# A change to a kernel

A Trainium2 kernel in raw Bass. Each change is traced through the code before it is run; then its result is given, and at the end why.

## The inputs

From the reference program:

~~~python
kernel_name = 'mk_gnn_ffn_d1_gnn_r8_2e3fff'
~~~

The reference program's inputs, by name, type and shape:

~~~text
x: float32 [3125, 1024]
src: int32 [50000]
dst: int32 [50000]
L0_gnn_W: float32 [1024, 1024]
L0_gnn_att_src: float32 [4, 256]
L0_gnn_att_dst: float32 [4, 256]
L0_gnn_bias: float32 [1024]
L0_ffn_weight: float32 [1024, 1024]
L0_ffn_bias: float32 [1024]
~~~

## The kernel

This version passes the check below. Parts that the changes do not touch are left out, as marked.

~~~python
import concourse.bass as bass
from concourse import mybir
from contextlib import ExitStack
F32 = mybir.dt.float32
BF16 = mybir.dt.bfloat16
I32 = mybir.dt.int32
ALU = mybir.AluOpType
ACT = mybir.ActivationFunctionType
AX = mybir.AxisListType
P = 128
N = 3125
D = 1024
E = 50000
HEADS = 4
C = D // HEADS
KC = D // P
TILES = -(-N // P)
NP = TILES * P
LAST_ROWS = N - (TILES - 1) * P
SUB = 2
ET = -(-E // (SUB * P))
EC = ET * SUB
EP = EC * P
STEPS = -(-(ET + TILES - 1) // 4) * 4
KCOLS = 2 * P
HCOLS = 17
HBATCH = 24
HPAD = HCOLS * HBATCH
# ... lines 29 to 31 left out
GPAD = GCOLS * (GFILLS + GSLOTS)
BIG = 1e38
FAR = 1 << 20
SLOTS = 2
EPS = 1e-5
SLOPE = 0.2
QBLOCK = 32
QB = D // QBLOCK
# ... lines 40 to 43 left out
ROW_SCALE = 2.0 ** 9
class Chain:
    def __init__(self, eng, sem):
        self.eng, self.sem, self.base, self.n = eng, sem, 0, 0
    def link(self, ins):
        ins.then_inc(self.sem, 1)
        self.n += 1
        self.eng.wait_ge(self.sem, self.base + self.n)
    def enter(self, i, per):
        back = (self.base, self.n, per)
        self.base = i * per + (self.base + self.n)
        self.n = 0
        return back
    def leave(self, back, turns):
        base, n, per = back
        assert self.n == per, (self.n, per)
        self.base, self.n = base, n + per * turns
# ... lines 61 to 65 left out
    chain.link(nc.vector.tensor_reduce(out=scale, in_=blocks(src), axis=AX.X, op=ALU.max, apply_absolute_value=True))
# ... lines 67 to 71 left out
    chain.link(nc.vector.scalar_tensor_tensor(out=y, in0=step, scalar=6.0625, in1=y, op0=ALU.mult, op1=ALU.subtract))
    chain.link(nc.vector.tensor_scalar(y.bitcast(I32), y.bitcast(I32), -(1 << 18), None, ALU.bitwise_and))
    chain.link(nc.vector.scalar_tensor_tensor(out=y, in0=step, scalar=6.0, in1=y, op0=ALU.mult, op1=ALU.subtract))
    return nc.vector.tensor_tensor(out=blocks(out), in0=blocks(y), in1=spread(scale), op=ALU.mult)
SCALE_LINKS = 2
ROUND_LINKS = 5
# ... lines 78 to 82 left out
def inverse_root(nc, chain, root, value, out, tmp):
    chain.link(nc.vector.reciprocal(out, root))
    chain.link(nc.vector.tensor_scalar(tmp, out, out, value, ALU.mult, ALU.mult))
    chain.link(nc.vector.tensor_scalar(tmp, tmp, -0.5, 1.5, ALU.mult, ALU.add))
    chain.link(nc.vector.tensor_tensor(out=out, in0=out, in1=tmp, op=ALU.mult))
STAT_LINKS = 2
ROOT_LINKS = 4
def program(nc, x, src, dst, W, att_src, att_dst, gnn_bias, ffn_w, ffn_bias, out, upto=4):
    d_xnT = nc.dram_tensor("d_xnT", (TILES, P, D), F32, kind="Internal").ap()
    d_xp = nc.dram_tensor("d_xp", (NP, 2 * D), F16, kind="Internal").ap()
    d_own = nc.dram_tensor("d_own", (NP, D), F32, kind="Internal").ap()
# ... lines 94 to 97 left out
    d_segmax = nc.dram_tensor("d_segmax", (EP, HEADS), F32, kind="Internal").ap()
    d_head = nc.dram_tensor("d_head", (EP, 2 * HEADS), F32, kind="Internal").ap()
    d_num = nc.dram_tensor("d_num", (ET, SUB * P * HEADS), F32, kind="Internal").ap()
    d_tile = nc.dram_tensor("d_tile", (KCOLS,), I32, kind="Internal").ap()
    whole = ExitStack()
    def maker(ctx):
        def sb(name, shape, dt=F32):
            return ctx.enter_context(nc.sbuf_tensor(name, shape, dt))
        def ps(name, shape, dt=F32):
            return ctx.enter_context(nc.psum_tensor(name, shape, dt))
        def sem(name):
            return ctx.enter_context(nc.semaphore(name))
        return sb, ps, sem
# ... lines 111 to 117 stand in the diff
        part = lambda a, b: tables[:, a * SUB * KCOLS:b * SUB * KCOLS]
        dstT = part(0, 1)
        srcT = part(1, 2).bitcast(I32)
        numT = part(2, 6).rearrange("p (h k) -> p h k", h=HEADS)
        numT16 = part(6, 14).bitcast(F16).rearrange("p (k v b) -> p k v b", v=2 * HEADS, b=2)
        xp_scale = sb("xp_scale", [P, 1])
        xp_inverse = sb("xp_inverse", [P, 1])
        wd_scale = sb("wd_scale", [P, 1])
        wd_inverse = sb("wd_inverse", [P, 1])
        tile_row = sb("tile_row", [1, KCOLS], I32)
        wdT = sb("wdT", [P, KC, 2, D], F16)
        front = ExitStack()
        with front:
            sb, ps, sem = maker(front)
            w = sb("w", [P, KC, D])
            dst1 = sb("dst1", [P, HPAD], I32)
            src1 = sb("src1", [P, GPAD], I32)
            dfirst = sb("dfirst", [1, ET], I32)
            wf = sb("wf", [P, KC, D])
            largest = sb("largest", [P, 2])
# ... lines 138 to 143 stand in the diff
        if upto >= 3:
            back = ExitStack()
            with back:
                sb, ps, sem = maker(back)
                acc = sb("acc", [P, TILES, D])
                zsum = sb("zsum", [P, TILES, 2 * HEADS])
                aggregate(nc, maker, locals())
                if upto >= 4:
# ... lines 152 to 198 stand in the diff
        xnT_out = [sem(f"xnT_out{j}") for j in range(2)]
        lg_done = sem("lg_done")
# ... lines 201 to 353 stand in the diff
        @block.tensor
        def _(pe):
# ... lines 356 to 387 stand in the diff
                for j in range(2):
                    t = 2 * i + j
                    pe.wait_ge(lg_kept, t - 1)
                    both(t, j)
            for t in range(TILES - 3, TILES - 1):
                pe.wait_ge(lg_kept, t - 1)
                both(t, t % 2, stop=(t == HBATCH - 1))
            pe.wait_ge(lg_kept, TILES - 2)
            tile(TILES - 1, 0)
            logit(TILES - 1, 0)
def project(nc, maker, g):
    ident, logits, self_num = g["ident"], g["logits"], g["self_num"]
    srcT, dstT, numT, tile_row, wdT = (g[k] for k in ("srcT", "dstT", "numT", "tile_row", "wdT"))
    w, dst1, src1, dfirst, count, ones, upper = (g[k] for k in ("w", "dst1", "src1", "dfirst", "count", "ones", "upper"))
    d_xnT, d_xp, d_asrc, d_node, d_src, d_dst = (g[k] for k in ("d_xnT", "d_xp", "d_asrc", "d_node", "d_src", "d_dst"))
    d_segmax, d_head, d_num, d_tile, ffn_w = (g[k] for k in ("d_segmax", "d_head", "d_num", "d_tile", "ffn_w"))
    d_own, wf, largest = g["d_own"], g["wf"], g["largest"]
    numT16, xp_scale, xp_inverse, wd_scale, wd_inverse = (
        g[k] for k in ("numT16", "xp_scale", "xp_inverse", "wd_scale", "wd_inverse"))
    CH = KCOLS // P
    ctx = ExitStack()
    with ctx:
        sb, ps, sem = maker(ctx)
        xnT = [sb(f"pxnT{j}", [P, KC, P]) for j in range(3)]
# ... lines 412 to 415 left out
        scale = sb("q_scale", [P, QB])
# ... lines 417 to 429 left out
        tables, at = g["tables"], [EC * 2 * HEADS + n * CH * SUB * P for n in (0, 1, 2, 2 + HEADS)]
        head = tables[:, 0:at[0]].rearrange("p (c v) -> p c v", v=2 * HEADS)
        srow, drow, nrow = (tables[:, a:b].rearrange("p (c e) -> p c e", c=CH) for a, b in zip(at, at[1:]))
        first = sb("first", [P, 2 * HEADS])
# ... lines 434 to 450 left out
        step_i = sb("step_i", [P, CH], I32)
        ntile_i = sb("ntile_i", [P, CH], I32)
# ... lines 453 to 460 left out
        xp_ps = [ps(f"xp_ps{j}", [P, D]) for j in range(3)]
        g_ps = ps("g_ps", [P, D])
        asrc_out = sem("asrc_out")
        flat_ready = sem("flat_ready")
        flat_out = sem("flat_out")
        iotas = sem("iotas")
        idx_ready = sem("idx_ready")
        gathered = [sem(f"gathered{j}") for j in range(GSLOTS)]
        xnT_in = [sem(f"pxnT_in{j}") for j in range(3)]
# ... lines 470 to 476 stand in the diff
        powers_ready = sem("powers_ready")
        xp_low = sem("xp_low")
        wd_high = sem("wd_high")
        num_high = sem("num_high")
        num_low = sem("num_low")
        wq_ready = sem("wq_ready")
# ... lines 483 to 512 left out
        pool_turn = sem("pool_turn2")
# ... lines 514 to 516 left out
        def _(sp):
            def load(t, j):
                sp.wait_ge(xp_done, t + 1)
                sp.dma_start(xnT[j][:, :, :].rearrange("p c n -> p (c n)"),
                             d_xnT[bass.ds(t, 1), :, :].rearrange("o p n -> (o p) n")).then_inc(xnT_in[j], 16)
            def store(t, j):
                sp.wait_ge(xp_low, t + 1 + 3)
                sp.dma_start(d_xp[bass.ds(t * P, P), :], xp[j][:, :, :].rearrange("p a n -> p (a n)")).then_inc(xp_out[j], 16)
                sp.dma_start(d_own[bass.ds(t * P, P), :], own_row[j][:, :]).then_inc(xp_out[j], 16)
# ... lines 526 to 534 left out
            for j in range(3):
                sp.wait_ge(xp_out[j], 32 * len(range(j, TILES, 3)))
        @block.gpsimd
        def _(pool):
            def gather(out, table, index, signal):
                nc.gpsimd.indirect_dma_start(
                    out=out, out_offset=None, in_=table,
                    in_offset=bass.IndirectOffsetOnAxis(ap=index, axis=0)).then_inc(signal, 16)
            nc.gpsimd.dma_start(d_asrc.rearrange("(t p) h -> p t h", p=P), logits[:, :, 0:HEADS]).then_inc(asrc_out, 16)
            nc.gpsimd.iota(irow[:, :], pattern=[[1, ET]], base=0, channel_multiplier=0,
                           allow_small_or_imprecise_dtypes=True).then_inc(iotas, 1)
            nc.gpsimd.iota(kcol[:, :], pattern=[[P, CH]], base=0, channel_multiplier=1,
                           allow_small_or_imprecise_dtypes=True).then_inc(iotas, 1)
            pool.wait_ge(asrc_out, 16)
            with pool.Fori(0, GFILLS // GSLOTS) as i:
                for s in range(GSLOTS):
                    pool.wait_ge(idx_ready, i * GSLOTS + s + 1)
                    pool.sem_inc(pool_turn, 1)
# ... lines 553 to 565 left out
            nc.gpsimd.dma_start(tile_row[:, :], d_tile.unsqueeze(0)).then_inc(tile_out, 16)
# ... lines 567 to 574 left out
            for t in range(TILES):
                nc.gpsimd.indirect_dma_start(
                    out=d_head, out_offset=bass.IndirectOffsetOnAxis(ap=start_i[:, t:t + 1], axis=0),
                    in_=node[:, t, :], in_offset=None, bounds_check=EP - 1, oob_is_err=False).then_inc(scattered, 16)
            pool.wait_ge(node_out, 16)
            gather(first[:, :], d_node, dst1[:, 0:1], first_in)
            pool.wait_ge(scattered, 16 * TILES)
            nc.gpsimd.dma_start(head[:, :, :].rearrange("p c v -> p (c v)"),
                                d_head.rearrange("(p c) v -> p (c v)", c=EC)).then_inc(head_in, 16)
            pool.wait_ge(num_ready, 1)
            nc.gpsimd.dma_start(d_num.rearrange("i e -> (i e)").rearrange("(p c) -> p c", c=EC * HEADS),
# ... lines 586 to 589 left out
            pool.wait_ge(tile_out, 32)
        @block.vector
        def _(dve):
            own = Chain(dve, dve_own)
            def fill(s, column):
                nc.vector.tensor_copy(idx[s][:, :], src1[:, bass.ds(column, GCOLS)]).then_inc(idx_ready, 1)
# ... lines 596 to 601 stand in the diff
            dve.wait_ge(most_spread, 1)
            power_scale(nc, own, g_ps[:, 2 * P:2 * P + 1], low[:, 0:1], xp_scale[:, :], xp_inverse[:, :], 4)
            power_scale(nc, own, g_ps[:, 2 * P + 1:2 * P + 2], low[:, 1:2], wd_scale[:, :], wd_inverse[:, :], 13)
            nc.vector.sem_inc(powers_ready, 1)
            nc.vector.memset(zero_t[:, :], 0.0)
            nc.vector.tensor_copy(dstf[:, :], dst1[:, 0:EC])
            own.link(nc.vector.tensor_copy(srcf[:, :], src1[:, 0:EC]))
            nc.vector.sem_inc(flat_ready, 1)
            own.link(nc.vector.tensor_tensor_scan(cinc[:, :], count[:, :], zero_t[:, :], 0.0, ALU.add, ALU.add))
            nc.vector.tensor_tensor(out=cinc[:, :], in0=cinc[:, :], in1=count[:, :], op=ALU.subtract).then_inc(cexc_ready, 1)
            own.link(nc.vector.tensor_scalar(tf_i[:, :], dfirst[:, :], 7, None, ALU.logical_shift_right))
            own.link(nc.vector.tensor_copy(tf[:, :], tf_i[:, :]))
            dve.wait_ge(iotas, 2)
            nc.vector.tensor_tensor(out=tf[:, :], in0=tf[:, :], in1=irow[:, :], op=ALU.add).then_inc(tf_ready, 1)
            dve.wait_ge(cum_done, 1)
            own.link(nc.vector.tensor_scalar(has[:, :], count[:, :], 0.0, None, ALU.is_gt))
            own.link(nc.vector.tensor_tensor(out=startf[:, :], in0=g_ps[:, 0:TILES], in1=count[:, :], op=ALU.subtract))
            own.link(nc.vector.scalar_tensor_tensor(out=startf[:, :], in0=has[:, :], scalar=-float(2 * EP), in1=startf[:, :],
                                                    op0=ALU.mult, op1=ALU.add))
            own.link(nc.vector.tensor_scalar(startf[:, :], startf[:, :], float(2 * EP), None, ALU.add))
            own.link(nc.vector.tensor_scalar(lastf[:, :], g_ps[:, 0:TILES], -1.0, 0.0, ALU.add, ALU.max))
# ... lines 623 to 629 left out
            nc.vector.sem_inc(plan_read, 1)
# ... lines 631 to 636 left out
            nc.vector.sem_inc(plan_ready, 1)
# ... lines 638 to 642 left out
            def split(t, j):
                dve.wait_ge(xp_kept, t + 1 + 3)
                nc.vector.scalar_tensor_tensor(out=xp[j][:, 1, :], in0=xp_ps[j][:, :], scalar=xp_scale[:, :],
                                               in1=xp[j][:, 0, :], op0=ALU.mult, op1=ALU.subtract).then_inc(xp_low, 1)
            with dve.Fori(0, KC) as o:
                back = own.enter(o, SCALE_LINKS + 2 + ROUND_LINKS)
# ... lines 649 to 652 left out
                round_to_grid(nc, own, wq[:, :], step[:, :], scale[:, :], wq[:, :]).then_inc(wq_ready, 1)
# ... lines 654 to 662 left out
                cols = bass.ds(o * P, P)
                nc.vector.scalar_tensor_tensor(
                    out=wdT[:, :, 1, cols], in0=g_ps[:, :].rearrange("p (c n) -> p c n", n=P), scalar=wd_scale[:, :],
                    in1=wdT[:, :, 0, cols], op0=ALU.mult, op1=ALU.subtract).then_inc(wtr_kept, 1)
# ... lines 667 to 674 left out
            nc.vector.tensor_copy(ends[:, 2, :], dstf[:, EC - 1:EC].to_broadcast([P, HEADS])).then_inc(ends_ready, 1)
# ... lines 676 to 685 left out
            nc.vector.tensor_tensor(out=cin[:, 1:P], in0=carry[:, 0:P - 1], in1=joins[:, 1:P], op=ALU.add).then_inc(cin_ready, 1)
# ... lines 687 to 703 left out
            nc.vector.sem_inc(node_ready, 1)
            nc.vector.tensor_tensor(out=nself_v, in0=nself_v, in1=node[:, :, HEADS:2 * HEADS],
                                    op=ALU.subtract).then_inc(nself_ready, 1)
# ... lines 707 to 715 left out
            nc.vector.tensor_tensor(out=edge, in0=edge, in1=head[:, :, HEADS:2 * HEADS], op=ALU.subtract).then_inc(logit_ready, 1)
# ... lines 717 to 728 left out
            nc.vector.tensor_tensor(out=by_head(HEADS, 0), in0=numT[:, :, :], in1=by_head(0, 0),
                                    op=ALU.subtract).then_inc(num_low, 1)
        @block.scalar
        def _(act):
            act.sem_inc(xp_kept, 3)
            def keep(t, j, n):
                act.wait_ge(xp_done, t + 1 + 3)
                if n is not None:
                    act.wait_ge(xp_out[j], n)
                nc.scalar.activation(own_row[j][:, :], xp_ps[j][:, :], ACT.Copy)
                nc.scalar.activation(xp[j][:, 0, :], xp_ps[j][:, :], ACT.Copy, scale=xp_scale[:, :]).then_inc(xp_kept, 1)
            def keep_w(o):
                act.wait_ge(wtr_done, o + 1 + 1)
                nc.scalar.activation(wdT[:, :, 0, bass.ds(o * P, P)], g_ps[:, :].rearrange("p (c n) -> p c n", n=P),
                                     ACT.Copy, scale=wd_scale[:, :]).then_inc(wd_high, 1)
            act.wait_ge(powers_ready, 1)
            for t in range(3):
                keep(t, t, None)
            keep_w(0)
            with act.Fori(1, KC) as i:
                for j in range(3):
                    keep(3 * i + j, j, 32 * i)
                keep_w(i)
            keep(TILES - 1, 0, 32 * KC)
# ... lines 753 to 756 left out
            nc.scalar.activation(segmax[:, :, :], asrc[:, 0:EC, :], ACT.Exp).then_inc(num_ready, 1)
            act.wait_ge(steps_done, 1)
            for h in range(HEADS):
                half = slice((h % 2) * SUB * KCOLS, (h % 2 + 1) * SUB * KCOLS)
                last = nc.scalar.activation(numT[:, h, :], xp_ps[1 + h // 2][:, half], ACT.Copy, scale=NUM_SCALE)
            last.then_inc(num_high, 1)
            act.wait_ge(num_low, 1)
            nc.scalar.activation(numT[:, :, :], numT16[:, :, 0:HEADS, 0].rearrange("p k h -> p h k"), ACT.Copy)
            nc.scalar.activation(numT16[:, :, HEADS:2 * HEADS, 1], numT16[:, :, HEADS:2 * HEADS, 0], ACT.Copy)
        @block.tensor
        def _(pe):
# ... lines 768 to 773 stand in the diff
            pe.wait_ge(cexc_ready, 1)
            nc.tensor.matmul(g_ps[:, 0:TILES], upper[:, :], count[:, :], start=True, stop=False)
            nc.tensor.matmul(g_ps[:, 0:TILES], ones[:, :], cinc[:, :], start=False, stop=True).then_inc(cum_done, 1)
            pe.wait_ge(tf_ready, 1)
            nc.tensor.matmul(g_ps[:, 512:512 + ET], ones[0:1, :], tf[:, :], start=True, stop=True).then_inc(stair_done, 1)
            def tile(t, j, n):
                pe.wait_ge(xnT_in[j], n)
                pe.wait_ge(xp_low, t + 1)
                for c in range(KC):
                    for half in range(2):
                        last = nc.tensor.matmul(xp_ps[j][:, half * 512:(half + 1) * 512], xnT[j][:, c, :],
                                                w[:, c, half * 512:(half + 1) * 512], start=(c == 0), stop=(c == KC - 1))
                last.then_inc(xp_done, 1)
            pe_tiles = 3
            with pe.Fori(0, KC) as i:
# ... lines 789 to 793 left out
                for c in range(KC):
                    last = nc.tensor.transpose(g_ps[:, c * P:(c + 1) * P], wq[:, c * P:(c + 1) * P], ident[:, :])
# ... lines 796 to 798 left out
            pe.wait_ge(wtr_kept, KC + 1)
# ... lines 800 to 803 left out
            nc.tensor.transpose(g_ps[:, 512:512 + HEADS], cin[:, :], ident[0:HEADS, 0:HEADS]).then_inc(cinT_done, 1)
            pe.wait_ge(rows_ready, 1)
            pe.wait_ge(xp_low, TILES + 3)
            for c in range(CH):
                for u in range(SUB):
                    sub = slice(u * P, (u + 1) * P)
                    at = u * KCOLS + c * P
# ... lines 811 to 818 left out
def aggregate(nc, maker, g):
# ... lines 820 to 824 left out
    with ctx:
        sb, ps, sem = maker(ctx)
# ... lines 827 to 842 left out
        pool_turn = sem("pool_turn3")
        block = ctx.enter_context(nc.Block())
        flat = acc[:, :, :].rearrange("p t n -> p (t n)")
        cut = TILES * D // 2
        col = lambda table, u, k, n=1: table.rearrange("p (u k) -> p u k", u=SUB)[:, u, bass.ds(k, n)]
        @block.gpsimd
        def _(pool):
# ... lines 850 to 855 left out
            def refill(k, s):
                pool.wait_ge(idx_ready, k + 1)
                pool.wait_ge(mm_done, SUB * (k + 1))
                pool.sem_inc(pool_turn, 1)
                gather(s)
            nc.gpsimd.iota(iota16[:, :], pattern=[[1, P]], base=0, channel_multiplier=0,
                           allow_small_or_imprecise_dtypes=True).then_inc(iota_made, 1)
# ... lines 863 to 865 left out
            nc.gpsimd.memset(flat[:, cut:], 0.0).then_inc(cleared, 1)
# ... lines 867 to 870 left out
        def _(dve):
            def indices(k):
                return srcT.rearrange("p (u k) -> p u k", u=SUB)[:, :, bass.ds(k, 1)].rearrange("p u o -> p (u o)")
            def one_hots(k, j):
                dve.wait_ge(mm_done, SUB * (k + 1))
                for u in range(SUB):
                    nc.vector.tensor_scalar(hot[j][u][:, :], iota16[:, :], col(dstT, u, k), None,
                                            ALU.is_equal).then_inc(hot_ready, 1)
            def weights(k, j, s):
                for u in range(SUB):
                    dve.wait_ge(hot_ready, SUB * k + u + 1)
                    dve.wait_ge(mm_done, SUB * (k + 2) + u + 1)
                    nc.vector.tensor_tensor(
# ... lines 884 to 886 left out
                        .to_broadcast([P, HEADS, P // 2, 2]), op=ALU.mult).then_inc(low_ready, 1)
# ... lines 888 to 896 left out
            with dve.Fori(0, STEPS // TURN) as i:
                for j in range(TURN):
# ... lines 899 to 908 left out
                    nc.vector.tensor_tensor(out=s_acc, in0=sum_ps[j % 2][:, :], in1=s_acc, op=ALU.add).then_inc(added, 1)
        @block.scalar
        def _(act):
            with act.Fori(0, STEPS // TURN) as i:
                for j in range(TURN):
                    k = TURN * i + j
                    for u in range(SUB):
                        act.wait_ge(hot_ready, SUB * k + u + 1)
                        act.wait_ge(mm_done, SUB * (k + 2) + u + 1)
                        for h in range(HEADS):
                            last = nc.scalar.activation(wgt[j % 2][u][:, h, :], hot[j][u][:, :], ACT.Copy,
                                                        scale=col(numT[:, h, :], u, k))
                        last.then_inc(high_ready, 1)
        @block.tensor
        def _(pe):
            pe.sem_inc(mm_done, SUB * TURN)
            pe.sem_inc(added, 2)
# ... lines 926 to 944 left out
def finish(nc, maker, g):
    x, gnn_bias, ffn_bias, out, d_own = (g[k] for k in ("x", "gnn_bias", "ffn_bias", "out", "d_own"))
    ident, self_num, wdT, acc, zsum, tables = (g[k] for k in ("ident", "self_num", "wdT", "acc", "zsum", "tables"))
# ... lines 948 to 950 left out
    with ctx:
        sb, ps, sem = maker(ctx)
        h1 = [tables[:, j * D:(j + 1) * D] for j in range(2)]
        xn = [tables[:, j * D:(j + 1) * D] for j in range(2, 4)]
# ... lines 955 to 966 left out
        stats = sb("fstats", [P, 2, 6])
        mv = [sb(f"fmv{j}", [P, 2]) for j in range(2)]
        std = [sb(f"fstd{j}", [P, 1]) for j in range(2)]
        rstd = [sb(f"frstd{j}", [P, 1]) for j in range(2)]
        shift = [sb(f"fshift{j}", [P, 1]) for j in range(2)]
        newton = sb("fnewton", [P, 1])
        scale = [sb(f"fscale{j}", [P, QB]) for j in range(2)]
        inv = [sb(f"finv{j}", [P, QB]) for j in range(2)]
        tr_ps = [ps(f"ftr_ps{j}", [P, D]) for j in range(2)]
        mm_ps = [ps(f"fmm_ps{j}", [P, D]) for j in range(2)]
        bias_in = sem("bias_in")
        x_in = [sem(f"fx_in{j}") for j in range(2)]
# ... lines 979 to 985 left out
        var_ready = sem("fvar_ready")
        std_ready = sem("fstd_ready")
        rstd_ready = sem("frstd_ready")
        xn_ready = sem("fxn_ready")
# ... lines 990 to 992 left out
        tr_done = sem("ftr_done")
# ... lines 994 to 1003 left out
        def _(sp):
            sp.dma_start(biasb[:, 0, :], gnn_bias.partition_broadcast(P)).then_inc(bias_in, 16)
            sp.dma_start(biasb[:, 1, :], ffn_bias.partition_broadcast(P)).then_inc(bias_in, 16)
            def load(t, j, n=P):
                sp.wait_ge(x1_ready, t + 1)
                sp.dma_start(own_row[j][:, :], d_own[bass.ds(t * P, P), :]).then_inc(own_in[j], 16)
                sp.dma_start(xr[j][0:n, :], x[bass.ds(t * P, n), :]).then_inc(x_in[j], 16)
            def store(t, j, n=P):
                sp.wait_ge(summed, t + 1 + SLOTS)
                sp.dma_start(out[bass.ds(t * P, n), :], lin[j][0:n, :]).then_inc(stored[j], 16)
# ... lines 1014 to 1028 left out
        def _(pool):
            def bias(t, j):
# ... lines 1031 to 1067 left out
        def _(dve):
# ... lines 1069 to 1078 left out
            def mix(t, j):
                dve.wait_ge(own_scaled, t + 1)
                dve.wait_ge(x1b_ready, t + 1)
                for h in range(HEADS):
                    cols = slice(h * C, (h + 1) * C)
                    last = nc.vector.scalar_tensor_tensor(
# ... lines 1085 to 1099 left out
            def root(t, j):
                dve.wait_ge(std_ready, t + 1)
                inverse_root(nc, own, std[j][:, :], mv[j][:, 1:2], rstd[j][:, :], newton[:, :])
                nc.vector.scalar_tensor_tensor(out=shift[j][:, :], in0=mv[j][:, 0:1], scalar=-1.0, in1=rstd[j][:, :],
                                               op0=ALU.mult, op1=ALU.mult).then_inc(rstd_ready, 1)
# ... lines 1105 to 1115 left out
            def turn(t, j, n, first=False, last=False):
                if not last:
                    mix(t + 1, 1 - j)
                scales(t, j)
                if not first:
                    low(t - 1, 1 - j)
                if not last:
                    x1(t + 1, 1 - j, n)
                grid(t, j)
                if not last:
                    root(t + 1, 1 - j)
# ... lines 1127 to 1131 left out
            with dve.Fori(0, TILES // 2 - 1) as i:
                back = own.enter(i, 2 * links)
# ... lines 1134 to 1140 left out
        def _(act):
# ... lines 1142 to 1144 left out
            def scale_own(t, j, n):
                act.wait_ge(own_in[j], 16 * (n + 1))
                for h in range(HEADS):
                    cols = slice(h * C, (h + 1) * C)
                    last = nc.scalar.activation(own_row[j][:, cols], own_row[j][:, cols], ACT.Copy,
                                                scale=self_w[:, bass.ds(t, 1), h:h + 1].rearrange("p o h -> p (o h)"))
                last.then_inc(own_scaled, 1)
            def norm(t, j):
                act.wait_ge(var_ready, t + 1)
                nc.scalar.activation(std[j][:, :], mv[j][:, 1:2], ACT.Sqrt).then_inc(std_ready, 1)
                act.wait_ge(tr_done, t + 1)
                act.wait_ge(rstd_ready, t + 1)
                nc.scalar.activation(xn[j], h1[j], ACT.Identity, bias=shift[j][:, :], scale=rstd[j][:, :]).then_inc(xn_ready, 1)
            def high(t, j):
                act.wait_ge(tr_done, t + 1 + SLOTS)
                act.wait_ge(mm_done, t + 1)
                nc.scalar.activation(xqT[j][:, 0, :, :].rearrange("p c n -> p (c n)"), tr_ps[j][:, :], ACT.Copy,
                                     scale=ROW_SCALE).then_inc(high_ready, 1)
# ... lines 1163 to 1198 left out
        def _(pe):
# ... lines 1200 to 1206 left out
            def products(t, j):
                pe.wait_ge(low_ready, t + 1)
                pe.wait_ge(lin_ready, t + 1)
                for c in range(KC):
                    for a, b in ((0, 0), (0, 1), (1, 0)):
                        for half in range(2):
                            cols = slice(half * 512, (half + 1) * 512)
# ... lines 1214 to 1238 left out
~~~

## The check

Each version is built for the chip and then run in the instruction-level simulator with its race detector on. The run must end, and the outputs must be finite and agree with the reference within bounds. A version can fail by a data race, a semaphore race, a deadlock, NaN or inf, wrong values, a read of memory that it has not written, or a refusal by the build. The simulator fills memory that was never written with NaN and refuses most reads of bytes that still belong to an earlier tile.

## Change 1, to the kernel above

~~~diff
--- before.py
+++ after.py
@@ -111,7 +111,6 @@
     with whole:
         sb, ps, sem = maker(whole)
         ident = sb("ident", [P, P])
-        iota = sb("iota", [P, P])
         logits = sb("logits", [P, TILES, 2 * HEADS])
         self_num = sb("self_num", [P, TILES, HEADS])
         tables = sb("tables", [P, 14 * SUB * KCOLS])
@@ -138,6 +137,7 @@
             count = sb("count", [P, TILES])
             ones = sb("ones", [P, P])
             upper = sb("upper", [P, P])
+            wf_in = sem("wf_in")
             normalise(nc, maker, locals())
             if upto >= 2:
                 project(nc, maker, locals())
@@ -152,47 +152,57 @@
                     finish(nc, maker, locals())
 def normalise(nc, maker, g):
     x, src, dst, W, att_src, att_dst = g["x"], g["src"], g["dst"], g["W"], g["att_src"], g["att_dst"]
-    ident, iota, logits = g["ident"], g["iota"], g["logits"]
+    ident, logits = g["ident"], g["logits"]
     w, dst1, src1, dfirst, count, ones, upper = (g[k] for k in ("w", "dst1", "src1", "dfirst", "count", "ones", "upper"))
+    XS = 4
     ctx = ExitStack()
     with ctx:
         sb, ps, sem = maker(ctx)
-        attb = sb("attb", [P, 2, D])
+        att_row = sb("att_row", [2 * KC, P])
+        attT = sb("attT", [P, 2, KC])
         wa = sb("wa", [P, KC, 2 * HEADS])
-        wprod = [sb(f"wprod{j}", [P, D]) for j in range(2)]
-        dlo_i = sb("dlo_i", [P, HPAD], I32)
-        dlo = sb("dlo", [P, HPAD], BF16)
-        dhi = sb("dhi", [P, HPAD], BF16)
+        digit = sb("digit", [P, HPAD], I32)
+        dlo = sb("dlo", [P, HPAD, 2], BF16)
+        dhi = sb("dhi", [P, HPAD, 2], BF16)
         iota_b = sb("iota_b", [P, P], BF16)
         hot_hi = sb("hot_hi", [P, HPAD, 32], BF16)
         hot_lo = [sb(f"hot_lo{j}", [P, HCOLS, P], BF16) for j in range(2)]
         zeros = g["tables"][:, 0:EC * 2 * HEADS]
-        xt = [sb(f"xt{j}", [P, D]) for j in range(2)]
         xn = [g["tables"][:, EC * 2 * HEADS + j * D:EC * 2 * HEADS + (j + 1) * D] for j in range(2)]
+        room = g["wdT"][:, :, :, :].rearrange("p c a n -> p (c a n)").bitcast(F32)
+        xt = [room[:, j * D:(j + 1) * D] for j in range(XS)]
+        wT = [room[:, (XS + j) * D:(XS + j + 1) * D] for j in range(2)]
         xnT = [sb(f"xnT{j}", [P, KC, P]) for j in range(2)]
+        part_max = sb("part_max", [P, KC])
         stats = sb("stats", [P, 2, 6])
         mv = [sb(f"mv{j}", [P, 2]) for j in range(2)]
         std = [sb(f"std{j}", [P, 1]) for j in range(2)]
         rstd = [sb(f"rstd{j}", [P, 1]) for j in range(2)]
+        shift = [sb(f"shift{j}", [P, 1]) for j in range(2)]
         newton = sb("newton", [P, 1])
         tr_ps = [ps(f"tr_ps{j}", [P, D]) for j in range(2)]
         lg_ps = [ps(f"lg_ps{j}", [P, 512]) for j in range(2)]
         hist_ps = ps("hist_ps", [P, 512])
+        wa_ps = ps("wa_ps", [P, 512])
         made = sem("made")
         pads_set = sem("pads_set")
         edges_in = sem("edges_in")
         att_in = sem("att_in")
         w_in = sem("w_in")
-        wf_in = sem("wf_in")
         zeroed = sem("zeroed")
-        wprod_ready = sem("wprod_ready")
-        wprod_free = sem("wprod_free")
+        att_turned = sem("att_turned")
+        att_kept = sem("att_kept")
+        wT_done = sem("wT_done")
+        wT_kept = sem("wT_kept")
+        wa_done = sem("wa_done")
+        wa_kept = sem("wa_kept")
         hi_ready = sem("hi_ready")
         lo_ready = sem("lo_ready")
         lo_free = sem("lo_free")
-        x_in = [sem(f"x_in{j}") for j in range(2)]
+        x_in = [sem(f"x_in{j}") for j in range(XS)]
         var_ready = sem("var_ready")
         std_ready = sem("std_ready")
+        rstd_ready = sem("rstd_ready")
         xn_ready = sem("xn_ready")
         tr_done = sem("tr_done")
         xnT_ready = sem("xnT_ready")
@@ -201,153 +211,157 @@
         lg_kept = sem("lg_kept")
         dve_own = sem("dve_own1")
         pool_own = sem("pool_own1")
-        pool_turn = sem("pool_turn")
         dve_turn = sem("dve_turn")
         block = ctx.enter_context(nc.Block())
-        def rows(t, n=P):
-            return x[bass.ds(t * P, n), :]
+        TURNS = TILES // XS
+        assert TILES == TURNS * XS + 1
         @block.sync
         def _(sp):
-            sp.wait_ge(pads_set, 2)
-            cut = (P - 1) * EC
-            for tile, vec in ((dst1, dst), (src1, src)):
-                sp.dma_start(tile[0:P - 1, 0:EC], vec[0:cut].rearrange("(p c) -> p c", c=EC)).then_inc(edges_in, 16)
-                sp.dma_start(tile[P - 1:P, 0:E - cut], vec[cut:E].unsqueeze(0)).then_inc(edges_in, 16)
+            for a, vec in enumerate((att_src, att_dst)):
+                sp.dma_start(att_row[a * KC:(a + 1) * KC, :], vec.rearrange("h (u c) -> (h u) c", c=P)).then_inc(att_in, 16)
+            def load(t, j, n=P):
+                sp.wait_ge(xn_ready, t + 1)
+                sp.dma_start(xt[j][0:n, :], x[bass.ds(t * P, n), :]).then_inc(x_in[j], 16)
+            for c in range(KC):
+                sp.dma_start(w[:, c, :], W[c * P:(c + 1) * P, :]).then_inc(w_in, 16)
+                if c % 2:
+                    load(c // 2, c // 2)
+                if c == 1:
+                    sp.wait_ge(pads_set, 2)
+                    cut = (P - 1) * EC
+                    for tile, vec in ((dst1, dst), (src1, src)):
+                        sp.dma_start(tile[0:P - 1, 0:EC], vec[0:cut].rearrange("(p c) -> p c", c=EC)).then_inc(edges_in, 16)
+                        sp.dma_start(tile[P - 1:P, 0:E - cut], vec[cut:E].unsqueeze(0)).then_inc(edges_in, 16)
             sp.dma_start(dfirst[:, :], dst[0:(ET - 1) * SUB * P + 1:SUB * P].unsqueeze(0),
                          allow_slow_non_contiguous=True).then_inc(edges_in, 16)
-            sp.dma_start(attb[:, 0, :], att_src.rearrange("h c -> (h c)").partition_broadcast(P)).then_inc(att_in, 16)
-            sp.dma_start(attb[:, 1, :], att_dst.rearrange("h c -> (h c)").partition_broadcast(P)).then_inc(att_in, 16)
-            def load(t, j, n=P):
-                sp.wait_ge(xn_ready, t + 1)
-                sp.dma_start(xt[j][0:n, :], rows(t, n)).then_inc(x_in[j], 16)
-            load(0, 0)
-            load(1, 1)
-            sp.dma_start(w[:, :, :], W.rearrange("(c p) n -> p c n", p=P)).then_inc(w_in, 16)
-            sp.dma_start(g["wf"][:, :, :], g["ffn_w"].rearrange("(c p) n -> p c n", p=P)).then_inc(wf_in, 16)
-            def store(t, j, n):
+            def store(t, j):
                 sp.wait_ge(xnT_ready, t + 1)
                 sp.dma_start(g["d_xnT"][bass.ds(t, 1), :, :].rearrange("o p n -> (o p) n"),
                              xnT[j][:, :, :].rearrange("p c n -> p (c n)")).then_inc(xnT_out[j], 16)
-            with sp.Fori(0, TILES // 2 - 1) as i:
-                for j in range(2):
-                    load(2 * i + j + 2, j)
-                    store(2 * i + j, j, i)
+            with sp.Fori(0, TURNS - 1) as i:
+                for j in range(XS):
+                    load(XS * i + j + XS, j)
+                    store(XS * i + j, j % 2)
             load(TILES - 1, 0, LAST_ROWS)
-            for t in range(TILES - 3, TILES):
-                store(t, t % 2, t // 2)
+            sp.dma_start(g["wf"][:, :, :], g["ffn_w"].rearrange("(c p) n -> p c n", p=P)).then_inc(g["wf_in"], 16)
+            for t in range(TILES - 1 - XS, TILES):
+                store(t, t % 2)
             sp.wait_ge(xnT_out[0], 16 * (TILES // 2 + 1))
             sp.wait_ge(xnT_out[1], 16 * (TILES // 2))
-            sp.wait_ge(made, 4)
-            sp.dma_start(g["d_head"].rearrange("(p c) v -> p (c v)", c=EC), zeros[:, :]).then_inc(zeroed, 16)
-            sp.wait_ge(zeroed, 16)
         @block.gpsimd
         def _(pool):
             own = Chain(pool, pool_own)
             own.link(nc.gpsimd.memset(ident[:, :], 0.0))
             nc.gpsimd.affine_select(out=ident[:, :], in_=ident[:, :], compare_op=ALU.not_equal, fill=1.0, base=0,
                                     pattern=[[-1, P]], channel_multiplier=1).then_inc(made, 1)
-            nc.gpsimd.iota(iota[:, :], pattern=[[1, P]], base=0, channel_multiplier=0,
+            nc.gpsimd.iota(iota_b[:, :], pattern=[[1, P]], base=0, channel_multiplier=0,
                            allow_small_or_imprecise_dtypes=True).then_inc(made, 1)
-            own.link(nc.gpsimd.iota(iota_b[:, :], pattern=[[1, P]], base=0, channel_multiplier=0,
-                                    allow_small_or_imprecise_dtypes=True))
             own.link(nc.gpsimd.memset(upper[:, :], 1.0))
             nc.gpsimd.affine_select(out=upper[:, :], in_=upper[:, :], compare_op=ALU.is_ge, fill=0.0, base=0,
-                                    pattern=[[1, P]], channel_multiplier=-1).then_inc(made, 1)
-            nc.gpsimd.memset(zeros[:, :], 0.0).then_inc(made, 1)
-            pool.wait_ge(att_in, 32)
-            pool.wait_ge(w_in, 16)
-            with pool.Fori(0, KC) as i:
-                for s in range(2):
-                    pool.wait_ge(wprod_free, 2 * i + s + 1)
-                    pool.sem_inc(pool_turn, 1)
-                    nc.gpsimd.tensor_tensor(out=wprod[s][:, :], in0=w[:, bass.ds(i, 1), :].rearrange("p o n -> p (o n)"),
-                                            in1=attb[:, s, :], op=ALU.mult).then_inc(wprod_ready, 1)
+                                    pattern=[[1, P]], channel_multiplier=-1)
+            own.link(nc.gpsimd.memset(zeros[:, :], 0.0))
+            nc.gpsimd.dma_start(g["d_head"].rearrange("(p c) v -> p (c v)", c=EC), zeros[:, :]).then_inc(zeroed, 16)
+            pool.wait_ge(zeroed, 16)
         @block.vector
         def _(dve):
             own = Chain(dve, dve_own)
             nc.vector.memset(dst1[:, :], NP - 1).then_inc(pads_set, 1)
             nc.vector.memset(src1[:, :], 0).then_inc(pads_set, 1)
             nc.vector.memset(ones[:, :], 1.0)
-            nc.vector.sem_inc(xn_ready, SLOTS)
-            nc.vector.sem_inc(wprod_free, SLOTS)
-            dve.wait_ge(edges_in, 16 * 5)
-            own.link(nc.vector.tensor_scalar(dlo_i[:, :], dst1[:, :], P - 1, None, ALU.bitwise_and))
-            own.link(nc.vector.tensor_copy(dlo[:, :], dlo_i[:, :]))
-            own.link(nc.vector.memset(dlo[:, EC:HPAD], 255.0))
-            own.link(nc.vector.tensor_scalar(dlo_i[:, :], dst1[:, :], 7, None, ALU.logical_shift_right))
-            own.link(nc.vector.tensor_copy(dhi[:, :], dlo_i[:, :]))
-            dve.wait_ge(made, 4)
-            nc.vector.tensor_tensor(
-                out=hot_hi[:, :, :], in0=dhi[:, :].unsqueeze(2).to_broadcast([P, HPAD, 32]),
-                in1=iota_b[:, 0:32].unsqueeze(1).to_broadcast([P, HPAD, 32]), op=ALU.is_equal).then_inc(hi_ready, 1)
-            with dve.Fori(0, KC) as i:
-                for s in range(2):
-                    dve.wait_ge(wprod_ready, 2 * i + s + 1)
-                    nc.vector.tensor_reduce(
-                        out=wa[:, bass.ds(i, 1), s * HEADS:(s + 1) * HEADS].rearrange("p o h -> p (o h)"),
-                        in_=wprod[s][:, :].rearrange("p (h c) -> p h c", c=C), axis=AX.X, op=ALU.add).then_inc(wprod_free, 1)
-            def one_hot(b, j):
-                dve.wait_ge(lo_free, b + 1)
-                nc.vector.tensor_tensor(
-                    out=hot_lo[j][:, :, :],
-                    in0=dlo[:, bass.ds(b * HCOLS, HCOLS)].unsqueeze(2).to_broadcast([P, HCOLS, P]),
-                    in1=iota_b[:, :].unsqueeze(1).to_broadcast([P, HCOLS, P]),
-                    op=ALU.is_equal).then_inc(lo_ready, 1)
+            dve.sem_inc(xn_ready, XS)
+            dve.wait_ge(att_turned, 1)
+            nc.vector.tensor_copy(attT[:, :, :], lg_ps[0][:, 0:2 * KC].rearrange("p (a c) -> p a c", a=2)).then_inc(att_kept, 1)
             def stat(t, j, n):
                 dve.wait_ge(x_in[j], 16 * (n + 1))
                 nc.vector.bn_stats(stats[:, 0, :], xt[j][:, 0:512])
                 own.link(nc.vector.bn_stats(stats[:, 1, :], xt[j][:, 512:1024]))
                 dve.sem_inc(dve_turn, 1)
-                own.link(nc.vector.bn_aggr(mv[j][:, :], stats[:, :, :].rearrange("p a b -> p (a b)")))
-                nc.vector.tensor_scalar(mv[j][:, 1:2], mv[j][:, 1:2], EPS, None, ALU.add).then_inc(var_ready, 1)
-            def norm(t, j):
+                own.link(nc.vector.bn_aggr(mv[j % 2][:, :], stats[:, :, :].rearrange("p a b -> p (a b)")))
+                nc.vector.tensor_scalar(mv[j % 2][:, 1:2], mv[j % 2][:, 1:2], EPS, None, ALU.add).then_inc(var_ready, 1)
+            def root(t, s):
                 dve.wait_ge(std_ready, t + 1)
-                inverse_root(nc, own, std[j][:, :], mv[j][:, 1:2], rstd[j][:, :], newton[:, :])
-                dve.wait_ge(tr_done, t + 1)
-                nc.vector.tensor_scalar(xn[j][:, :], xt[j][:, :], mv[j][:, 0:1], rstd[j][:, :], ALU.subtract,
-                                        ALU.mult).then_inc(xn_ready, 1)
+                dve.wait_ge(xn_ready, t + XS - 1)
+                inverse_root(nc, own, std[s][:, :], mv[s][:, 1:2], rstd[s][:, :], newton[:, :])
+                nc.vector.scalar_tensor_tensor(out=shift[s][:, :], in0=mv[s][:, 0:1], scalar=-1.0, in1=rstd[s][:, :],
+                                               op0=ALU.mult, op1=ALU.mult).then_inc(rstd_ready, 1)
             stat(0, 0, 0)
-            with dve.Fori(0, TILES // 2) as i:
-                back = own.enter(i, 2 * (STAT_LINKS + ROOT_LINKS))
-                for j in range(2):
-                    stat(2 * i + j + 1, 1 - j, i + j)
-                    norm(2 * i + j, j)
-                    one_hot(2 * i + j, j)
-            own.leave(back, TILES // 2)
-            norm(TILES - 1, 0)
-            dve.wait_ge(wf_in, 16)
-            for n, weight in enumerate((w, g["wf"])):
-                nc.vector.tensor_reduce(out=g["largest"][:, n:n + 1], in_=weight[:, :, :].rearrange("p c n -> p (c n)"),
-                                        axis=AX.X, op=ALU.max, apply_absolute_value=True)
+            for c in range(KC):
+                dve.wait_ge(w_in, 16 * (c + 1))
+                last = nc.vector.tensor_reduce(out=part_max[:, c:c + 1], in_=w[:, c, :], axis=AX.X, op=ALU.max,
+                                               apply_absolute_value=True)
+            own.link(last)
+            nc.vector.tensor_reduce(out=g["largest"][:, 0:1], in_=part_max[:, :], axis=AX.X, op=ALU.max)
+            dve.wait_ge(edges_in, 16 * 5)
+            own.link(nc.vector.tensor_scalar(digit[:, :], dst1[:, :], P - 1, None, ALU.bitwise_and))
+            own.link(nc.vector.tensor_copy(dlo[:, :, :], digit[:, :].unsqueeze(2).to_broadcast([P, HPAD, 2])))
+            own.link(nc.vector.memset(dlo[:, EC:HPAD, :], 255.0))
+            own.link(nc.vector.tensor_scalar(digit[:, :], dst1[:, :], 7, None, ALU.logical_shift_right))
+            own.link(nc.vector.tensor_copy(dhi[:, :, :], digit[:, :].unsqueeze(2).to_broadcast([P, HPAD, 2])))
+            dve.wait_ge(made, 2)
+            def hots(out, digits, cols, width):
+                shape = [P, cols, width // 2, 2]
+                return nc.vector.tensor_tensor(
+                    out=out.rearrange("p c (n b) -> p c n b", b=2), in0=digits.unsqueeze(2).to_broadcast(shape),
+                    in1=iota_b[:, 0:width].rearrange("p (n b) -> p n b", b=2).unsqueeze(1).to_broadcast(shape), op=ALU.is_equal)
+            hots(hot_hi[:, :, :], dhi[:, :, :], HPAD, 32).then_inc(hi_ready, 1)
+            def one_hot(b, s):
+                dve.wait_ge(lo_free, b + 1)
+                hots(hot_lo[s][:, :, :], dlo[:, bass.ds(b * HCOLS, HCOLS), :], HCOLS, P).then_inc(lo_ready, 1)
+            with dve.Fori(0, TURNS) as i:
+                back = own.enter(i, XS * (STAT_LINKS + ROOT_LINKS))
+                for j in range(XS):
+                    t = XS * i + j
+                    stat(t + 1, (j + 1) % XS, i + (j + 1) // XS)
+                    root(t, j % 2)
+                    one_hot(t, j % 2)
+            own.leave(back, TURNS)
+            root(TILES - 1, 0)
             dve.wait_ge(lo_free, SLOTS + HBATCH)
             nc.vector.tensor_copy(count[:, :], hist_ps[:, 0:TILES])
         @block.scalar
         def _(act):
-            def root(t, j):
+            def root(t, s):
                 act.wait_ge(var_ready, t + 1)
-                nc.scalar.activation(std[j][:, :], mv[j][:, 1:2], ACT.Sqrt).then_inc(std_ready, 1)
-            def tile(t, j, n):
+                nc.scalar.activation(std[s][:, :], mv[s][:, 1:2], ACT.Sqrt).then_inc(std_ready, 1)
+            def norm(t, j):
+                act.wait_ge(rstd_ready, t + 1)
+                act.wait_ge(tr_done, t + 1)
+                nc.scalar.activation(xn[j % 2][:, :], xt[j][:, :], ACT.Identity, bias=shift[j % 2][:, :],
+                                     scale=rstd[j % 2][:, :]).then_inc(xn_ready, 1)
+            def tile(t, s, n):
                 act.wait_ge(tr_done, t + 1 + SLOTS)
                 act.wait_ge(lg_done, t + 1)
                 if n is not None:
-                    act.wait_ge(xnT_out[j], n)
-                nc.scalar.activation(xnT[j][:, :, :].rearrange("p c n -> p (c n)"), tr_ps[j][:, :],
+                    act.wait_ge(xnT_out[s], n)
+                nc.scalar.activation(xnT[s][:, :, :].rearrange("p c n -> p (c n)"), tr_ps[s][:, :],
                                      ACT.Copy).then_inc(xnT_ready, 1)
-            def keep(t, j):
+            def keep(t, s):
                 act.wait_ge(lg_done, t + 1 + SLOTS)
-                nc.scalar.activation(logits[:, bass.ds(t, 1), :].rearrange("p o v -> p (o v)"), lg_ps[j][:, 0:2 * HEADS],
+                nc.scalar.activation(logits[:, bass.ds(t, 1), :].rearrange("p o v -> p (o v)"), lg_ps[s][:, 0:2 * HEADS],
                                      ACT.Copy).then_inc(lg_kept, 1)
             root(0, 0)
-            root(1, 1)
-            tile(0, 0, None)
-            root(2, 0)
-            tile(1, 1, None)
-            keep(0, 0)
-            with act.Fori(1, TILES // 2) as i:
-                for j in range(2):
-                    root(2 * i + j + 1, 1 - j)
-                    tile(2 * i + j, j, 16 * i)
-                    keep(2 * i + j - 1, 1 - j)
+            for c in range(KC):
+                act.wait_ge(wT_done, c + 1)
+                if c >= 2:
+                    act.wait_ge(wa_done, c - 1)
+                nc.scalar.activation(wT[c % 2][:, :], tr_ps[c % 2][:, :], ACT.Copy).then_inc(wT_kept, 1)
+            act.wait_ge(wa_done, KC)
+            nc.scalar.activation(wa[:, :, :].rearrange("p c v -> p (c v)"), wa_ps[:, 0:KC * 2 * HEADS], ACT.Copy).then_inc(wa_kept, 1)
+            def turn(t, j, n, first=None):
+                root(t + 1, (j + 1) % 2)
+                norm(t, j)
+                if first is None or first >= 1:
+                    tile(t - 1, (j + 1) % 2, n)
+                if first is None or first >= 2:
+                    keep(t - 2, j % 2)
+            for t in range(XS):
+                turn(t, t, 16 if t == 3 else None, first=t)
+            with act.Fori(1, TURNS) as i:
+                for j in range(XS):
+                    turn(XS * i + j, j, 16 * (2 * i + (j - 1) // 2))
+            norm(TILES - 1, 0)
+            tile(TILES - 2, 1, 16 * (TILES // 2 - 1))
+            keep(TILES - 3, 0)
             tile(TILES - 1, 0, 16 * (TILES // 2))
             keep(TILES - 2, 1)
             keep(TILES - 1, 0)
@@ -356,32 +370,57 @@
             pe.sem_inc(tr_done, SLOTS)
             pe.sem_inc(lg_done, SLOTS)
             pe.sem_inc(lo_free, SLOTS)
-            pe.wait_ge(made, 4)
-            pe.wait_ge(hi_ready, 1)
-            def tile(t, j):
-                pe.wait_ge(xn_ready, t + 1 + SLOTS)
+            pe.wait_ge(made, 2)
+            pe.wait_ge(att_in, 32)
+            nc.tensor.transpose(lg_ps[0][:, 0:2 * KC], att_row[:, :], ident[0:2 * KC, 0:2 * KC]).then_inc(att_turned, 1)
+            def turn_w(c):
+                pe.wait_ge(w_in, 16 * (c + 1))
+                if c >= 2:
+                    pe.wait_ge(wT_kept, c - 1)
+                for n in range(KC):
+                    last = nc.tensor.transpose(tr_ps[c % 2][:, n * P:(n + 1) * P], w[:, c, n * P:(n + 1) * P], ident[:, :])
+                last.then_inc(wT_done, 1)
+            def apply_w(c):
+                pe.wait_ge(wT_kept, c + 1)
+                per = KC // HEADS
+                for h in range(HEADS):
+                    at = c * 2 * HEADS + h
+                    for u in range(per):
+                        n = h * per + u
+                        last = nc.tensor.matmul(wa_ps[:, at:at + HEADS + 1:HEADS], wT[c % 2][:, n * P:(n + 1) * P],
+                                                attT[:, :, n], start=(u == 0), stop=(u == per - 1))
+                last.then_inc(wa_done, 1)
+            turn_w(0)
+            pe.wait_ge(att_kept, 1)
+            for c in range(KC):
+                if c + 1 < KC:
+                    turn_w(c + 1)
+                apply_w(c)
+            def tile(t, s):
+                pe.wait_ge(xn_ready, t + 1 + XS)
                 for c in range(KC):
-                    last = nc.tensor.transpose(tr_ps[j][:, c * P:(c + 1) * P], xn[j][:, c * P:(c + 1) * P], ident[:, :])
+                    last = nc.tensor.transpose(tr_ps[s][:, c * P:(c + 1) * P], xn[s][:, c * P:(c + 1) * P], ident[:, :])
                 last.then_inc(tr_done, 1)
-            def logit(t, j):
+            def logit(t, s):
                 pe.wait_ge(xnT_ready, t + 1)
                 for c in range(KC):
-                    last = nc.tensor.matmul(lg_ps[j][:, 0:2 * HEADS], xnT[j][:, c, :], wa[:, c, :], start=(c == 0),
+                    last = nc.tensor.matmul(lg_ps[s][:, 0:2 * HEADS], xnT[s][:, c, :], wa[:, c, :], start=(c == 0),
                                             stop=(c == KC - 1))
                 last.then_inc(lg_done, 1)
-            def counts(b, j, start, stop):
+            def counts(b, s, start, stop):
                 pe.wait_ge(lo_ready, b + 1)
                 for c in range(HCOLS):
                     last = nc.tensor.matmul(
-                        hist_ps[:, 0:32], hot_lo[j][:, c, :],
+                        hist_ps[:, 0:32], hot_lo[s][:, c, :],
                         hot_hi[:, bass.ds(b * HCOLS + c, 1), :].rearrange("p o v -> p (o v)"),
                         start=(start and c == 0), stop=(stop and c == HCOLS - 1))
                 last.then_inc(lo_free, 1)
-            def both(t, j, start=False, stop=False):
-                tile(t, j)
-                counts(t, j, start, stop)
-                logit(t, j)
-            pe.wait_ge(wprod_free, SLOTS + 2 * KC)
+            def both(t, s, start=False, stop=False):
+                tile(t, s)
+                counts(t, s, start, stop)
+                logit(t, s)
+            pe.wait_ge(wa_kept, 1)
+            pe.wait_ge(hi_ready, 1)
             both(0, 0, start=True)
             both(1, 1)
             with pe.Fori(1, TILES // 2 - 1) as i:
@@ -470,7 +509,7 @@
         xp_done = sem("xp_done")
         xp_kept = sem("xp_kept")
         xp_out = [sem(f"xp_out{j}") for j in range(3)]
-        most_ready = sem("most_ready")
+        largest_ready = sem("largest_ready")
         most_turned = sem("most_turned")
         most_row_ready = sem("most_row_ready")
         most_spread = sem("most_spread")
@@ -596,6 +635,9 @@
             nc.vector.sem_inc(xp_low, 3)
             for s in range(GSLOTS):
                 fill(s, s * GCOLS)
+            dve.wait_ge(g["wf_in"], 16)
+            nc.vector.tensor_reduce(out=largest[:, 1:2], in_=wf[:, :, :].rearrange("p c n -> p (c n)"), axis=AX.X, op=ALU.max,
+                                    apply_absolute_value=True).then_inc(largest_ready, 1)
             dve.wait_ge(most_turned, 1)
             own.link(nc.vector.tensor_reduce(out=most[:, :], in_=g_ps[0:2, 2 * P:3 * P], axis=AX.X, op=ALU.max))
             nc.vector.tensor_scalar(most_row[:, :], ident[0:2, 0:2], most[:, :], None, ALU.mult).then_inc(most_row_ready, 1)
@@ -768,6 +810,7 @@
             pe.sem_inc(xp_done, 3)
             pe.sem_inc(wtr_done, 1)
             pe.sem_inc(wtr_kept, 1)
+            pe.wait_ge(largest_ready, 1)
             nc.tensor.transpose(g_ps[0:2, 2 * P:3 * P], largest[:, :], ident[:, :]).then_inc(most_turned, 1)
             pe.wait_ge(most_row_ready, 1)
             nc.tensor.matmul(g_ps[:, 2 * P:2 * P + 2], ones[0:2, :], most_row[:, :], start=True, stop=True).then_inc(most_spread, 1)
~~~

### Trace

1. The hunks, in order:
   - Top level: `iota` is removed, and `wf_in` moves to the `front` scope.
   - `normalise` buffers: `attb`, `wprod` and `xt` go. `att_row`, `attT`, `part_max`, `shift`, `wa_ps` and paired digit tables come. `xt` and `wT` become views of `wdT`.
   - SP: W arrives as eight DMAs on `w_in`, x gets four slots, and the `wf` load moves late.
   - Pool: `made` drops to 2, and the `d_head` zeroing moves here.
   - DVE: `stat` and `root`, the maxima and the one-hots.
   - ACT: `norm`, the W copies, and `tile`/`keep` delayed.
   - PE: att and W transposes, then `apply_w`.
   - `project`: `largest_ready` replaces `most_ready`, with a late reduce of `wf`.

2. Views and space. `wdT` holds 8*2*1024 F16 values, or 8192 F32 columns; four `xt` and two `wT` use 6144. `zeros` is 392*8 = 3136 columns of `tables`, and `xn` covers 3136..5183 of 7168, so they are disjoint. PSUM is 4 banks for `tr_ps`, 2 for `lg_ps`, 1 for `hist_ps` and 1 for `wa_ps`, exactly 8. In SBUF the removals (`iota`, `attb`, `wprod`, `xt`, about 25 KB) exceed the additions. These close.

3. Pool. Is each producer finished before use? `own.link` covers the `ident` memset before its select and the `zeros` memset before its DMA. `made` is raised after the `ident` select and after `iota_b`, and readers wait for 2. `upper` loses its increment, but its printed reader is in `project`, the next block. Closed by the block boundary.

4. Att path. Two DMAs fill 16 rows of `att_row`, and PE waits `att_in` 32, the total of both, so no partial count matters. The transpose takes [16,128] to [128,16] in `lg_ps[0]`. DVE copies it as `(a c)` with c = 2h+u, and PE waits `att_kept` before `apply_w`. Correct.

5. W arithmetic. `apply_w(c)` writes columns `at` and `at+4`, with at = 8c+h; the last pair is 59 and 63. Do the many `start` flags in one bank clobber sums? Each two-matmul group ends before the next starts, and the Trainium skill's PSUM page says `first_mm` clears bits, not data. Finished columns survive. `turn_w(c)` waits `wT_kept` c-1 (copy c-2), and ACT waits `wa_done` c-1 (apply c-2), so slots alternate safely.

6. W loading. SP runs `sp.dma_start(w[:, c, :], ...).then_inc(w_in, 16)` for c = 0..7. Between these SP waits only on `xn_ready` (1 to 4, all met by `dve.sem_inc(xn_ready, XS)`) and `pads_set`. No wait on `w_in` stands between them, so several W DMAs are in flight on one semaphore. PE does `pe.wait_ge(w_in, 16 * (c + 1))` and DVE the same before reducing `w[:, c, :]`. Can c = 0's value of 16 be met other than by DMA 0 alone? DMA 0 and DMA 1 have no wait between them at all, and each raises the count in shares as its engines finish. The Trainium skill's DMA page says completion is not FIFO per issuing engine. It describes this arithmetic: with two DMAs in flight on one semaphore, the wait for an earlier count can pass on the later DMA's increments while the earlier data is still stale.

7. Could another wait order it? `turn_w(0)` is preceded only by `made` and `att_in`. On DVE, `stat(0, 0, 0)` waits `x_in[0]`, for a DMA issued after W 0 and 1, but PE's `turn_w(0)` does not wait for it. For c = 3 the value 64 can include shares of DMAs 4 to 7. Only c = 7, with 128, equals the total. So seven of the eight thresholds are ambiguous, and the reads of `w[:, c, :]` are not strictly ordered after their writes. The suspicion stands.

8. x slots. `load(t)` waits `xn_ready` t+1. The initial 4 plus norm(t-4) gives t+1, so slot t%4 is free. `x_in[j]` is per slot: stat(24) uses slot 0 with n = 6, waiting 112, seven loads (0, 4, ..., 24). The next load of a slot follows norm of its old tile, so no two share the semaphore in flight. The tail rows 53..127 of tile 24 hold tile 20's written data.

9. `xn_ready` is raised by DVE first and ACT later. ACT's first `norm` needs `rstd_ready`, which follows DVE's `sem_inc` in program order. Root(t) waits t+3, that is 4 plus t-1 norms through norm(t-2), the last reader of that `shift`/`rstd` slot. It closes.

10. Chain counts. Each DVE turn has 2+4 links, and four turns make 24, matching `XS * (STAT_LINKS + ROOT_LINKS)`; `leave` uses 6 turns. One-hots run for b = 0..23 = `HBATCH`.

11. ACT and stores. In turn 4i+j the tile is 4i+j-1. At i=1, j=0, tile 3 waits 16*(2-1) = 16, store 1 on slot 1. At j=1, tile 4 waits 32, stores 0 and 2. At the tail, tile 23 waits 176 (eleven odd stores through 21) and tile 24 waits 192. SP loads 4..23 and stores 0..19 in five trips, then load 24 and stores 20..24.

12. Deadlock. ACT turn(t) needs var(t+1), which DVE makes before root(t); root(t) needs std(t), made in turn(t-1). PE's `lg_kept` t-1 comes from keep(t-2) in turn(t), before norm(t+1). No cycle appears.

13. `project`. DVE waits the whole single increment `wf_in` 16 before reducing the `wf` DMA's data, and PE waits `largest_ready`. Lines left out may hold other `wf` readers, and `aggregate`'s fetches are also unseen. The verdict does not rest on them.

14. Weighing. Every other access closes, with the four-slot x ring closed by `sp.wait_ge(xn_ready, t + 1)`. The fault is `w_in`: eight unserialised DMAs and waits on intermediate totals, met at the first W read. The forecast is a semaphore race report, since different increments can satisfy the wait. The doubt is whether the detector treats DMAs of one queue as ordered; a data race on `w` is the lesser alternative.

Verdict before the run: it fails with a semaphore race (chance of passing: 20 in 100).

### Result

The version failed with a semaphore race.

~~~text
SemaphoreRace: PE (I-633) waits for semaphore $105 w_in >= 16, which can be met by SP (I-54) (incremented it to 16) and also by SP (I-64) (incremented it to 64): on hardware the wait may pass after either.
~~~

## Trying a fix

Step 6 found it: PE's `w_in >= 16` in `turn_w(0)` accepts SP I-54, which reached 16, or SP I-64, which reached 64. Eight W DMAs share `$105`. Each chunk needs its own semaphore; DVE's matching waits need the same cure.

~~~diff
--- before.py
+++ after.py
@@ -189,5 +189,5 @@
         edges_in = sem("edges_in")
         att_in = sem("att_in")
-        w_in = sem("w_in")
+        w_in = [sem(f"w_in{c}") for c in range(KC)]
         zeroed = sem("zeroed")
         att_turned = sem("att_turned")
@@ -224,5 +224,5 @@
                 sp.dma_start(xt[j][0:n, :], x[bass.ds(t * P, n), :]).then_inc(x_in[j], 16)
             for c in range(KC):
-                sp.dma_start(w[:, c, :], W[c * P:(c + 1) * P, :]).then_inc(w_in, 16)
+                sp.dma_start(w[:, c, :], W[c * P:(c + 1) * P, :]).then_inc(w_in[c], 16)
                 if c % 2:
                     load(c // 2, c // 2)
@@ -287,5 +287,5 @@
             stat(0, 0, 0)
             for c in range(KC):
-                dve.wait_ge(w_in, 16 * (c + 1))
+                dve.wait_ge(w_in[c], 16)
                 last = nc.vector.tensor_reduce(out=part_max[:, c:c + 1], in_=w[:, c, :], axis=AX.X, op=ALU.max,
                                                apply_absolute_value=True)
@@ -375,5 +375,5 @@
             nc.tensor.transpose(lg_ps[0][:, 0:2 * KC], att_row[:, :], ident[0:2 * KC, 0:2 * KC]).then_inc(att_turned, 1)
             def turn_w(c):
-                pe.wait_ge(w_in, 16 * (c + 1))
+                pe.wait_ge(w_in[c], 16)
                 if c >= 2:
                     pe.wait_ge(wT_kept, c - 1)
~~~

Each `w_in[c]` receives one increment of 16 from one DMA, and PE and DVE wait for exactly that total before touching `w[:, c, :]`. SP keeps its eight chunk loads and its order. The patch takes seven more semaphores in the scope of `normalise`, likely within the 256 on the core, of which some are reserved. The x ring, the `edges_in` total of 80 and the other counts close, so the remaining doubt is a second fault that the first report hid, perhaps in left-out lines. Chance of passing: 84 in 100.

The patched version passed the check.

The run confirms that one semaphore per chunk removes the reported race and that no second fault shows in this check; the patched version was not run on a chip. The patch cures the fault: PE and DVE now wait for the chunk that they read, and the eight loads can still be in flight together. It costs seven more semaphores and gives up no part of the change. The printed code shows no other such place to mend.

## Why change 1 failed

The Trainium skill's DMA page gives the deciding rule: where two DMAs in flight share a semaphore, a wait for less than their total can pass before the earlier one has landed. That page reports stale data observed on trn2, so a chip can read stale data in this way too; this kernel was not run there.

The earlier kernel loaded `w` in one DMA, and Pool waited for its full 16.

The trace in hindsight. The verdict before the run was right, and steps 6 and 7 decided it.

Step 13 set aside left-out lines and did not rest on them. The result settles the doubt in step 14: for this wait on `w_in`, the detector does not treat the increments of the W DMAs of one queue as ordered. The alternative data race on `w` was not reported. The pass of the patched version agrees with the closures in the other steps, without showing anything about a chip.

To carry over. When one DMA with a full-count wait is split into several, check whether the pieces can be in flight together on one semaphore while consumers wait for intermediate totals; if so, an intermediate total alone does not identify which data has landed, while the full total, or a semaphore per piece, does. A later piece on the same semaphore is harmless if its increment is ordered after the wait, or after the increments that the wait counts.
